# Two-layer compressed interaction network with MLP head over gathered embeddings

A Trainium2 kernel in raw Bass, and a series of changes to it. Each change is traced through the code, then its result is given.

The kernel scores 2048 rows in 16 blocks of 128, each block in two half-steps of eight embedding dimensions. Pool gathers embeddings, PE transposes them into `ps_t`, ACT evacuates them to `emb_t`, and SP stores them in `x_dram` and reloads them as shifted or broadcast tiles. DVE multiplies tiles into the nine-slot ring `prod`; for the products in `SPLIT`, ACT writes a rounded `high`, DVE the remainder `low`, and PE runs three passes of matmuls instead of one. PE accumulates in `acc0` and `acc1`, ACT applies the Relu, DVE sums over the dimensions, and a three-layer MLP for block b - 1 is threaded into block b. Ordering between engines comes from explicit semaphores with running counts, chiefly `made`, `used`, `high_made`, `low_made`, `transposed`, `emb_t_ready` and `x_stored`.

## The inputs

The reference program's inputs, by name, type and shape:

~~~text
dense_ctx: float32 [2048, 16]
ids: int32 [2048, 39]
tbl_0: float32 [1000, 16]
tbl_1: float32 [1000, 16]
tbl_2: float32 [125000, 16]
tbl_3: float32 [12500, 16]
tbl_4: float32 [1250, 16]
tbl_5: float32 [125000, 16]
tbl_6: float32 [12500, 16]
tbl_7: float32 [1250, 16]
tbl_8: float32 [1000, 16]
tbl_9: float32 [1250, 16]
tbl_10: float32 [1000, 16]
tbl_11: float32 [125000, 16]
tbl_12: float32 [1000, 16]
tbl_13: float32 [1250, 16]
tbl_14: float32 [125000, 16]
tbl_15: float32 [125000, 16]
tbl_16: float32 [125000, 16]
tbl_17: float32 [125000, 16]
tbl_18: float32 [1250, 16]
tbl_19: float32 [12500, 16]
tbl_20: float32 [1250, 16]
tbl_21: float32 [1000, 16]
tbl_22: float32 [125000, 16]
tbl_23: float32 [1000, 16]
tbl_24: float32 [1000, 16]
tbl_25: float32 [1250, 16]
tbl_26: float32 [1250, 16]
tbl_27: float32 [1000, 16]
tbl_28: float32 [125000, 16]
tbl_29: float32 [125000, 16]
tbl_30: float32 [1250, 16]
tbl_31: float32 [1000, 16]
tbl_32: float32 [1250, 16]
tbl_33: float32 [125000, 16]
tbl_34: float32 [12500, 16]
tbl_35: float32 [12500, 16]
tbl_36: float32 [125000, 16]
tbl_37: float32 [1000, 16]
tbl_38: float32 [125000, 16]
W_top1: float32 [208, 512]
b_top1: float32 [512]
W_top2: float32 [512, 256]
b_top2: float32 [256]
W_top3: float32 [256, 1]
L0_rec_W0: float32 [1521, 128]
L0_rec_W1: float32 [2496, 128]
~~~

## The kernel

This version passes the check below.

~~~python
import concourse.bass as bass
from concourse import mybir
from contextlib import ExitStack
BATCH, FIELDS, DIM, CH, HALF = 2048, 39, 16, 128, 64
PART = 128
BLOCKS = BATCH // PART
BLOCK_COLS = PART * DIM
STEPS = 2 * BLOCKS
COLS = BLOCK_COLS // 2
DIMS = DIM // 2
BANK = 512
XROWS = 2 * FIELDS
X_BLOCK = XROWS * BLOCK_COLS
SHIFTS = [[34, 14, 30], [8, 5, 1], [15, 28, 30], [11, 0, 9], [33, 2, 24]]
PAIRS0 = [(0, 1), (1, 2), (2, 3), (3, 4), (0, 2), (1, 3), (4, 0)]
K0 = 3 * FIELDS
XT, HT = 5, 4
PAIRS1 = [(t, u) for u in range(HT) for t in range(XT)]
N0, N1 = len(PAIRS0), len(PAIRS1)
L0, L1_EVEN, L1_ODD = 0, 1, 2
COUNT = [N0, N1, N1]
RING = 9
SPLIT = [[1, 3, 4], [2, 7, 9, 12, 14, 16, 18], [2, 4, 7, 9, 12, 14, 16, 18]]
EITHER = sorted(set(SPLIT[L1_EVEN] + SPLIT[L1_ODD]))
WHOLE = [c for c in range(N1) if c not in SPLIT[L1_EVEN] or c not in SPLIT[L1_ODD]]
HIGHS, LOWS = 3, 3
LAG = 2
GROUP = 2
EARLY = 4
SUM_CUR1, MLP1, SUM_DIRECT, MLP2 = 4, 7, 16, 9
def phases(layers, n, k):
    out = []
    for layer in layers:
        out.append((layer, n, k))
        n, k = n + COUNT[layer], k + len(SPLIT[layer])
    return out, n, k
PROLOGUE, N_FIRST, K_FIRST = phases([L0, L0], 0, 0)
BLOCK, n_end, k_end = phases([L1_EVEN, L0, L1_ODD, L0], N_FIRST, K_FIRST)
N_BLOCK, K_BLOCK = n_end - N_FIRST, k_end - K_FIRST
LAST = phases([L1_EVEN, L1_ODD], N_FIRST, K_FIRST)[0]
assert N_BLOCK % RING == 0 and K_BLOCK % HIGHS == K_BLOCK % LOWS == 0
def begins(phase, b):
    _, n, k = phase
    return n + N_BLOCK * b, k + K_BLOCK * b, n % RING, k % (HIGHS * LOWS)
def distance(phase, b, i, slots):
    if isinstance(b, int) and b == 0:
        some, k = PROLOGUE + BLOCK, phase[2] + i
    else:
        some, k = BLOCK + [(layer, n + N_BLOCK, k + K_BLOCK) for layer, n, k in
                           (LAST if phase in LAST[1:] else BLOCK)], phase[2] + i + K_BLOCK
    at = {first + j: n + c for layer, n, first in some for j, c in enumerate(SPLIT[layer])}
    return at[k] - at[k - slots] if k >= slots else 0
def groups(pairs, slot):
    out = []
    for c, (t, u) in enumerate(pairs):
        neighbours = c and pairs[c - 1] == ((t - 1, u - 1) if pairs is PAIRS0 else (t - 1, u))
        if neighbours and len(out[-1]) < GROUP and (slot + c) % RING:
            out[-1].append(c)
        else:
            out.append([c])
    return out
TCH = 5
TLAST = FIELDS * DIM - 4 * PART
H1, H2, CTX = 512, 256, 16
M1, M2 = H1 // PART, H2 // PART
KB = HALF + CTX
def cin_kernel(nc, ids, tables, ctx_t, w0a, w0b, w1, w1s, b1, b2, wt1a, wt1b, wt2, wt3, ident, out):
    fp32, fp32r, u32 = mybir.dt.float32, mybir.dt.float32r, mybir.dt.uint32
    ALU, ACT, AX = mybir.AluOpType, mybir.ActivationFunctionType, mybir.AxisListType
    with ExitStack() as ctx:
        def sb(name, shape, dt=fp32):
            return ctx.enter_context(nc.sbuf_tensor(name, shape, dt))
        def ps(name, shape):
            return ctx.enter_context(nc.psum_tensor(name, shape, fp32))
        def sem(name):
            return ctx.enter_context(nc.semaphore(name))
        x_dram = nc.dram_tensor("x_dram", [BLOCKS * XROWS * BLOCK_COLS], fp32, kind="Internal").ap()
        h_dram = nc.dram_tensor("h_dram", [2, HALF, COLS], fp32, kind="Internal").ap()
        ids_now = sb("ids_now", [PART, FIELDS], u32)
        emb = sb("emb", [PART, FIELDS * DIM])
        emb_t = sb("emb_t", [PART, TCH * PART])
        ident_sb = sb("ident_sb", [PART, PART])
        shift_x = sb("shift_x", [PART, len(SHIFTS), COLS])
        tile_x = sb("tile_x", [PART, 2, XT, COLS])
        tile_h = sb("tile_h", [PART, 2, HT, COLS])
        prod = sb("prod", [PART, RING, COLS])
        high = sb("high", [PART, HIGHS, COLS], fp32r)
        low = sb("low", [PART, LOWS, COLS], fp32r)
        cur0 = sb("cur0", [PART, 2, COLS])
        cur1 = sb("cur1", [PART, 2, COLS])
        w0_sb = sb("w0_sb", [K0, N0, CH])
        w1_sb = sb("w1_sb", [PART, len(WHOLE), CH])
        w0_high = sb("w0_high", [K0, len(SPLIT[L0]), CH], fp32r)
        w0_low = sb("w0_low", [K0, len(SPLIT[L0]), CH], fp32r)
        w1_high = sb("w1_high", [PART, len(EITHER), CH], fp32r)
        w1_low = sb("w1_low", [PART, len(EITHER), CH], fp32r)
        feat_a = sb("feat_a", [PART, PART])
        feat_b = sb("feat_b", [KB, PART])
        wt1a_sb = sb("wt1a_sb", [PART, H1])
        wt1b_sb = sb("wt1b_sb", [KB, H1])
        wt2_sb = sb("wt2_sb", [PART, M1, H2])
        wt3_sb = sb("wt3_sb", [PART, M2])
        b1_sb = sb("b1_sb", [PART, M1])
        b2_sb = sb("b2_sb", [PART, M2])
        hid1 = sb("hid1", [PART, M1, PART])
        hid2 = sb("hid2", [PART, M2, PART])
        y_now = sb("y_now", [1, PART])
        w0b_sb = prod[0:K0, 0, 0:N0 * CH].rearrange("p (c l) -> p c l", c=N0)
        w1s_sb = prod[:, 1:3, :].rearrange("p a (c l) -> p (a c) l", l=CH)[:, 0:len(EITHER), :]
        acc0 = ps("acc0", [PART, COLS])
        acc1 = ps("acc1", [PART, COLS])
        ps_t = ps("ps_t", [PART, 2, BANK])
        ps_m1 = ps("ps_m1", [PART, M1, PART])
        ps_m2 = ps("ps_m2", [PART, BANK])
        ids_in = sem("ids_in")
        first_ids_in = sem("first_ids_in")
        gathers_begun = sem("gathers_begun")
        gathered = sem("gathered")
        first_rows = [sem(f"first_rows_{c}") for c in range(TCH)]
        weights_in = sem("weights_in")
        w0_in = sem("w0_in")
        w0_ready = sem("w0_ready")
        transposed = sem("transposed")
        emb_t_ready = sem("emb_t_ready")
        first_transposed = sem("first_transposed")
        first_emb_t = sem("first_emb_t")
        x_stored = sem("x_stored")
        first_shift = [sem(f"first_shift_{t}") for t in range(len(SHIFTS))]
        shift_loaded = sem("shift_loaded")
        shift_loaded_1 = sem("shift_loaded_1")
        x_tiles_loaded = [sem("x_tiles_loaded_even"), sem("x_tiles_loaded_odd")]
        h_tiles_loaded = [sem("h_tiles_loaded_even"), sem("h_tiles_loaded_odd")]
        first_h = [sem(f"first_h_{u}") for u in range(HT)]
        h_stored = [sem("h_stored_even"), sem("h_stored_odd")]
        made = sem("made")
        used = sem("used")
        high_made = sem("high_made")
        low_made = sem("low_made")
        w1_in = sem("w1_in")
        context_in = sem("context_in")
        weights_high = sem("weights_high")
        weights_low = sem("weights_low")
        cur0_ready = sem("cur0_ready")
        cur1_ready = sem("cur1_ready")
        feat_b_ready = sem("feat_b_ready")
        feat_a_ready = sem("feat_a_ready")
        m1_done = sem("m1_done")
        m2_done = sem("m2_done")
        m3_done = sem("m3_done")
        hid1_ready = sem("hid1_ready")
        hid2_ready = sem("hid2_ready")
        y_ready = sem("y_ready")
        y_stored = sem("y_stored")
        SHIFT_SEM = 16 * 3 * len(SHIFTS)
        X_SEM, H_SEM = 16 * XT, 16 * HT
        XST_SEM, FIRST_XST = 16 * 4, 16 * 2 * TCH
        GATH_SEM = 16 * FIELDS
        block = ctx.enter_context(nc.Block())
        @block.sync
        def _(sp):
            def load_shift(x_at, p, to=shift_x, signals=[shift_loaded] * len(SHIFTS)):
                base = x_at + p * COLS
                for t, shifts in enumerate(SHIFTS):
                    for q, a in enumerate(shifts):
                        src = bass.AP(x_dram.tensor, base + a * BLOCK_COLS,
                                      [[BLOCK_COLS, FIELDS], [1, COLS]])
                        sp.dma_start(to[q * FIELDS:(q + 1) * FIELDS, t, :],
                                     src).then_inc(signals[t], 16)
            def load_x(x_at, p):
                base = x_at + p * COLS
                for t in range(XT):
                    src = bass.AP(x_dram.tensor, base + t * 8 * BLOCK_COLS,
                                  [[0, 16], [BLOCK_COLS, 8], [1, COLS]])
                    sp.dma_start(tile_x[:, p, t, :], src).then_inc(x_tiles_loaded[p], 16)
            def load_h(p, signals=None):
                for u in range(HT):
                    src = bass.AP(h_dram.tensor, p * HALF * COLS + u * 16 * COLS,
                                  [[COLS, 16], [0, 8], [1, COLS]])
                    sp.dma_start(tile_h[:, p, u, :], src
                                 ).then_inc(signals[u] if signals else h_tiles_loaded[p], 16)
            def store_x(x_at, blocks):
                sp.wait_ge(emb_t_ready, blocks)
                for copy in range(2):
                    base = x_at + copy * FIELDS * BLOCK_COLS
                    full = bass.AP(x_dram.tensor, base, [[PART, PART], [PART * PART, 4], [1, PART]])
                    rest = bass.AP(x_dram.tensor, base + 4 * PART * PART, [[PART, TLAST], [1, PART]])
                    sp.dma_start(full, emb_t[:, 0:4 * PART].rearrange("p (c b) -> p c b", c=4)
                                 ).then_inc(x_stored, 16)
                    sp.dma_start(rest, emb_t[0:TLAST, 4 * PART:]).then_inc(x_stored, 16)
            def store_first_x():
                for c in range(TCH):
                    m = PART if c < TCH - 1 else TLAST
                    sp.wait_ge(first_emb_t, c + 1)
                    for copy in range(2):
                        to = bass.AP(x_dram.tensor, copy * FIELDS * BLOCK_COLS + c * PART * PART,
                                     [[PART, m], [1, PART]])
                        sp.dma_start(to, emb_t[0:m, c * PART:(c + 1) * PART]).then_inc(x_stored, 16)
            def load_context(at, blocks):
                if not isinstance(blocks, int) or blocks:
                    sp.wait_ge(m1_done, blocks)
                sp.dma_start(feat_b[HALF:, :], ctx_t[:, bass.ds(at, PART)]).then_inc(context_in, 16)
            def store_h(p, steps):
                sp.wait_ge(cur0_ready, steps)
                sp.dma_start(h_dram[p], cur0[HALF:, p, :]).then_inc(h_stored[p], 16)
            sp.dma_start(ids_now[:, :], ids[:, 0:FIELDS]).then_inc(first_ids_in, 16)
            sp.dma_start(ident_sb[:, :], ident).then_inc(weights_in, 16)
            sp.dma_start(w0_sb[:, :, :], w0a).then_inc(w0_in, 16)
            sp.dma_start(w0b_sb, w0b).then_inc(w0_in, 16)
            sp.dma_start(w1s_sb, w1s).then_inc(w1_in, 16)
            sp.dma_start(w1_sb[:, :, :], w1).then_inc(weights_in, 16)
            sp.dma_start(wt1a_sb[:, :], wt1a).then_inc(weights_in, 16)
            sp.dma_start(wt1b_sb[:, :], wt1b).then_inc(weights_in, 16)
            sp.dma_start(wt2_sb[:, :, :], wt2).then_inc(weights_in, 16)
            sp.dma_start(wt3_sb[:, :], wt3).then_inc(weights_in, 16)
            sp.dma_start(b1_sb[:, :], b1).then_inc(weights_in, 16)
            sp.dma_start(b2_sb[:, :], b2).then_inc(weights_in, 16)
            store_first_x()
            sp.wait_ge(x_stored, FIRST_XST)
            load_shift(0, 0, shift_x, first_shift)
            load_shift(0, 1, tile_x[:, 1], [shift_loaded_1] * len(SHIFTS))
            load_x(0, 0)
            store_h(0, 1)
            sp.wait_ge(h_stored[0], 16)
            load_h(0, first_h)
            store_x(X_BLOCK, 1)
            sp.wait_ge(x_stored, FIRST_XST + XST_SEM)
            def body(b, more_x, more_h):
                value = (lambda v: v if isinstance(v, int) else sp.snap(v))
                x_now, x_next = value(b * X_BLOCK), value((b + 1) * X_BLOCK)
                x_after = value((b + 2) * X_BLOCK)
                stores_odd, stores_even = value(16 * (b + 1)), value(16 * (b + 2))
                relus_odd, relus_even = value(2 * b + 2), value(2 * b + 3)
                emb_blocks, x_stores = value(b + 2), value(FIRST_XST + XST_SEM * (b + 2))
                context_at = value(b * PART)
                store_h(1, relus_odd)
                if more_h:
                    load_shift(x_next, 0)
                sp.wait_ge(h_stored[1], stores_odd)
                load_h(1)
                load_x(x_now, 1)
                if more_h:
                    store_h(0, relus_even)
                    load_shift(x_next, 1)
                    sp.wait_ge(h_stored[0], stores_even)
                    load_h(0)
                    load_x(x_next, 0)
                if more_x:
                    store_x(x_after, emb_blocks)
                    sp.wait_ge(x_stored, x_stores)
                load_context(context_at, b)
            body(0, True, True)
            with sp.Fori(1, BLOCKS - 2) as b:
                body(b, True, True)
            body(BLOCKS - 2, False, True)
            body(BLOCKS - 1, False, False)
        @block.gpsimd
        def _(pool):
            def gather(b, rows_in):
                if isinstance(b, int) and b == 0:
                    pool.wait_ge(first_ids_in, 16)
                else:
                    pool.wait_ge(ids_in, 16 * b)
                pool.sem_inc(gathers_begun, 1)
                for f in range(FIELDS):
                    nc.gpsimd.indirect_dma_start(
                        out=emb[:, f * DIM:(f + 1) * DIM], out_offset=None, in_=tables[f],
                        in_offset=bass.IndirectOffsetOnAxis(ap=ids_now[:, f:f + 1], axis=0),
                    ).then_inc(rows_in(f), 16)
            def load_ids(b):
                pool.dma_start(ids_now[:, :], ids[:, bass.ds(b * FIELDS, FIELDS)]).then_inc(ids_in, 16)
            gather(0, lambda f: first_rows[f // 8])
            for c in range(TCH):
                pool.wait_ge(first_rows[c], 16 * min(8, FIELDS - 8 * c))
            load_ids(1)
            pool.wait_ge(first_transposed, TCH)
            gather(1, lambda f: gathered)
            with pool.Fori(2, BLOCKS) as b:
                pool.wait_ge(gathered, GATH_SEM * (b - 1))
                load_ids(b)
                pool.wait_ge(transposed, b - 1)
                gather(b, lambda f: gathered)
        @block.scalar
        def _(act):
            def relu0(b, p, l0_end, first=False):
                act.wait_ge(used, l0_end)
                if not first:
                    act.wait_ge(feat_b_ready, b)
                    act.wait_ge(h_stored[p], 16 * b)
                nc.scalar.activation(cur0[:, p, :], acc0[:, :], ACT.Relu).then_inc(cur0_ready, 1)
            def relu1(b, p, l1_end, first=False):
                act.wait_ge(used, l1_end)
                if not first:
                    act.wait_ge(feat_a_ready, b)
                nc.scalar.activation(cur1[:, p, :], acc1[:, :], ACT.Relu).then_inc(cur1_ready, 1)
            def evacuate_first():
                for c in range(TCH):
                    m = PART if c < TCH - 1 else TLAST
                    act.wait_ge(first_transposed, c + 1)
                    nc.scalar.activation(emb_t[0:m, c * PART:(c + 1) * PART],
                                         ps_t[0:m, c % 2, c // 2 * PART:(c // 2 + 1) * PART],
                                         ACT.Copy).then_inc(first_emb_t, 1)
            def evacuate(b):
                act.wait_ge(transposed, b)
                act.wait_ge(x_stored, FIRST_XST + XST_SEM * (b - 1))
                nc.scalar.activation(emb_t[:, 0:4 * PART], ps_t[:, 0, :], ACT.Copy)
                nc.scalar.activation(emb_t[0:TLAST, 4 * PART:], ps_t[0:TLAST, 1, 0:PART],
                                     ACT.Copy).then_inc(emb_t_ready, 1)
            def hidden1(b):
                act.wait_ge(m1_done, b + 1)
                for m in range(M1):
                    last = nc.scalar.activation(hid1[:, m, :], ps_m1[:, m, :], ACT.Relu,
                                                bias=b1_sb[:, m:m + 1])
                last.then_inc(hid1_ready, 1)
            def hidden2(b):
                act.wait_ge(m2_done, b + 1)
                for m in range(M2):
                    last = nc.scalar.activation(hid2[:, m, :], ps_m2[:, m * PART:(m + 1) * PART],
                                                ACT.Relu, bias=b2_sb[:, m:m + 1])
                last.then_inc(hid2_ready, 1)
            def score(b):
                act.wait_ge(m3_done, b + 1)
                if not (isinstance(b, int) and b == 0):
                    act.wait_ge(y_stored, 16 * b)
                nc.scalar.activation(y_now[:, :], ps_m2[0:1, 3 * PART:],
                                     ACT.Copy).then_inc(y_ready, 1)
                act.wait_ge(y_ready, b + 1)
                act.dma_start(out[:, bass.ds(b * PART, PART)], y_now[:, :]).then_inc(y_stored, 16)
            def round_high(phase, b, rows=PART, only=None):
                n, k, slot, part = begins(phase, b)
                for i, c in enumerate(SPLIT[phase[0]]):
                    if only is not None and c not in only:
                        continue
                    act.wait_ge(made, n + c + 1)
                    away = distance(phase, b, i, HIGHS)
                    if 0 < away < RING:
                        act.wait_ge(used, n + c + 1 - away)
                    nc.scalar.activation(high[0:rows, (part + i) % HIGHS, :],
                                         prod[0:rows, (slot + c) % RING, :],
                                         ACT.Copy).then_inc(high_made, 1)
            early, late = range(EARLY), range(EARLY, N1)
            evacuate_first()
            round_high(PROLOGUE[0], 0, K0)
            round_high(PROLOGUE[1], 0, K0, range(2))
            relu0(0, 0, N0, True)
            round_high(PROLOGUE[1], 0, K0, range(2, N0))
            evacuate(1)
            act.wait_ge(weights_in, 16 * 8)
            def body(b, more_x, more_h, mlp, first=False):
                even, odd = (BLOCK[0], BLOCK[2]) if more_h else LAST
                round_high(even, b, only=early)
                relu0(b, 1, begins(even, b)[0], first)
                round_high(even, b, only=late)
                if mlp:
                    hidden1(b - 1)
                if more_h:
                    round_high(BLOCK[1], b, K0)
                relu1(b, 0, begins(even, b)[0] + N1, first)
                round_high(odd, b, only=early)
                if more_h:
                    relu0(b + 1, 0, begins(odd, b)[0])
                if more_x:
                    evacuate(b + 2)
                round_high(odd, b, only=late)
                if mlp:
                    hidden2(b - 1)
                if more_h:
                    round_high(BLOCK[3], b, K0)
                relu1(b, 1, begins(odd, b)[0] + N1, first)
                if mlp:
                    score(b - 1)
            body(0, True, True, False, True)
            body(1, True, True, True)
            with act.Fori(2, BLOCKS - 2) as b:
                body(b, True, True, True)
            body(BLOCKS - 2, False, True, True)
            body(BLOCKS - 1, False, False, True)
            hidden1(BLOCKS - 1)
            hidden2(BLOCKS - 1)
            score(BLOCKS - 1)
            act.wait_ge(y_stored, 16 * BLOCKS)
        @block.vector
        def _(dve):
            def multiply(n, slot, group, a, b, rows):
                many = len(group)
                if not (isinstance(n, int) and n + many <= RING):
                    dve.wait_ge(used, n + many - RING)
                nc.vector.tensor_tensor(prod[0:rows, slot:slot + many, :], a, b,
                                        ALU.mult).then_inc(made, many)
            def subtract(phase, b, i, c, newest, rows):
                n, k, slot, part = begins(phase, b)
                dve.wait_ge(high_made, k + i + 1)
                away = distance(phase, b, i, LOWS)
                if away and c - away > newest - RING:
                    dve.wait_ge(used, n + c + 1 - away)
                nc.vector.tensor_tensor(low[0:rows, (part + i) % LOWS, :],
                                        prod[0:rows, (slot + c) % RING, :],
                                        high[0:rows, (part + i) % HIGHS, :].bitcast(fp32),
                                        ALU.subtract).then_inc(low_made, 1)
            def layer(phase, b, pairs, operands, rows, before={}, behind={}):
                n, k, slot, part = begins(phase, b)
                made_here, waiting = 0, list(enumerate(SPLIT[phase[0]]))
                for group in groups(pairs, slot):
                    for c in group:
                        if c in before:
                            before[c]()
                    multiply(n + made_here, (slot + made_here) % RING, group, *operands(group), rows)
                    made_here += len(group)
                    while waiting and (made_here > waiting[0][1] + LAG or made_here == len(pairs)):
                        i, c = waiting.pop(0)
                        subtract(phase, b, i, c, made_here - 1, rows)
                    for c in group:
                        if c in behind:
                            behind[c]()
            def layer0(phase, b, tiles, before={}):
                def operands(group):
                    (t, u), many = PAIRS0[group[0]], len(group)
                    return tiles[0:K0, t:t + many, :], tiles[0:K0, u:u + many, :]
                layer(phase, b, PAIRS0, operands, K0, before)
            def layer1(phase, b, p, before={}, behind={}):
                def operands(group):
                    (t, u), many = PAIRS1[group[0]], len(group)
                    h = tile_h[:, p, u:u + 1, :]
                    return tile_x[:, p, t:t + many, :], h.broadcast_to([PART, many, COLS]) if many > 1 else h
                dve.wait_ge(x_tiles_loaded[p], X_SEM * (b + 1))
                layer(phase, b, PAIRS1, operands, PART, before, behind)
            def sum_dims(cur, feat, ready):
                nc.vector.tensor_reduce(feat, cur.rearrange("l p (d b) -> l b (p d)", d=DIMS),
                                        AX.X, ALU.add).then_inc(ready, 1)
            def sum_direct(b):
                dve.wait_ge(cur0_ready, 2 * b + 2)
                if not (isinstance(b, int) and b == 0):
                    dve.wait_ge(m1_done, b)
                sum_dims(cur0[0:HALF], feat_b[0:HALF, :], feat_b_ready)
            def sum_cur1(b):
                dve.wait_ge(cur1_ready, 2 * b + 2)
                if not (isinstance(b, int) and b == 0):
                    dve.wait_ge(m1_done, b)
                sum_dims(cur1, feat_a[:, :], feat_a_ready)
            dve.wait_ge(w0_in, 32)
            nc.vector.tensor_tensor(w0_sb[:, :, :], w0_sb[:, :, :], w0b_sb, ALU.add).then_inc(w0_ready, 1)
            dve.wait_ge(w0_ready, 1)
            dve.wait_ge(w1_in, 16)
            split_weights = [(w0_sb[:, c, :], w0_high[:, i, :], w0_low[:, i, :])
                             for i, c in enumerate(SPLIT[L0])]
            split_weights += [(w1s_sb[:, i, :], w1_high[:, i, :], w1_low[:, i, :])
                              for i in range(len(EITHER))]
            for weights, w_high, _ in split_weights:
                nc.vector.tensor_copy(w_high, weights).then_inc(weights_high, 1)
            dve.wait_ge(weights_high, len(split_weights))
            for weights, w_high, w_low in split_weights:
                nc.vector.tensor_tensor(w_low, weights, w_high.bitcast(fp32),
                                        ALU.subtract).then_inc(weights_low, 1)
            dve.wait_ge(weights_low, len(split_weights))
            dve.wait_ge(first_shift[0], 16 * 3)
            newest = {}
            for c, tiles in enumerate(PAIRS0):
                newest.setdefault(max(tiles), c)
            layer0(PROLOGUE[0], 0, shift_x,
                   {c: lambda t=t: dve.wait_ge(first_shift[t], 16 * 3) for t, c in newest.items()})
            dve.wait_ge(shift_loaded_1, SHIFT_SEM)
            layer0(PROLOGUE[1], 0, tile_x[:, 1])
            def body(b, more_h, first=False):
                steps = (BLOCK[0], BLOCK[2]) if more_h else LAST
                for p in range(2):
                    behind = {}
                    if p == 0:
                        behind[SUM_DIRECT] = lambda: sum_direct(b)
                        if not first:
                            behind[SUM_CUR1] = lambda: sum_cur1(b - 1)
                    before = {}
                    if isinstance(b, int) and b == 0 and p == 0:
                        for u in range(HT):
                            before[XT * u] = lambda u=u: dve.wait_ge(first_h[u], 16)
                    else:
                        dve.wait_ge(h_tiles_loaded[p], H_SEM * (b + p))
                    layer1(steps[p], b, p, before, behind)
                    if more_h:
                        dve.wait_ge(shift_loaded, SHIFT_SEM * (2 * b + 1 + p))
                        layer0(BLOCK[2 * p + 1], b, shift_x)
            body(0, True, True)
            body(1, True)
            with dve.Fori(2, BLOCKS - 1) as b:
                body(b, True)
            body(BLOCKS - 1, False)
            sum_cur1(BLOCKS - 1)
        @block.tensor
        def _(pe):
            def transpose(b):
                first = isinstance(b, int) and b == 0
                if not first:
                    pe.wait_ge(gathered, GATH_SEM * b)
                    if isinstance(b, int) and b == 1:
                        pe.wait_ge(first_emb_t, TCH)
                    else:
                        pe.wait_ge(emb_t_ready, b - 1)
                for c in range(TCH):
                    m = PART if c < TCH - 1 else TLAST
                    if first:
                        pe.wait_ge(first_rows[c], m)
                        if c >= 2:
                            pe.wait_ge(first_emb_t, c - 1)
                    bank, at = (c % 2, c // 2) if first else (c // 4, c % 4)
                    last = nc.tensor.transpose(ps_t[0:m, bank, at * PART:(at + 1) * PART],
                                               emb[:, c * PART:c * PART + m], ident_sb[:, :])
                    if first:
                        last.then_inc(first_transposed, 1)
                if not first:
                    last.then_inc(transposed, 1)
            def layer(phase, b, acc, whole, w_high, w_low, split, rows, behind={}):
                n, k, slot, part = begins(phase, b)
                for c in range(COUNT[phase[0]]):
                    here = prod[0:rows, (slot + c) % RING]
                    if c in SPLIT[phase[0]]:
                        i, w = SPLIT[phase[0]].index(c), split.index(c)
                        there = high[0:rows, (part + i) % HIGHS]
                        pe.wait_ge(high_made, k + i + 1)
                        passes = [(w_high[:, w, :], there), (w_low[:, w, :], there),
                                  (w_high[:, w, :], low[0:rows, (part + i) % LOWS])]
                    else:
                        pe.wait_ge(made, n + c + 1)
                        passes = [(whole(c), here)]
                    for j, (stationary, moving) in enumerate(passes):
                        if j == 2:
                            pe.wait_ge(low_made, k + i + 1)
                        for half in range(COLS // BANK):
                            cols = slice(half * BANK, (half + 1) * BANK)
                            last = nc.tensor.matmul(acc[:, cols], stationary, moving[:, cols],
                                                    start=(c == 0), stop=(c == COUNT[phase[0]] - 1))
                    last.then_inc(used, 1)
                    if c in behind:
                        behind[c]()
            def layer0(phase, b, steps_before):
                if not isinstance(steps_before, int) or steps_before:
                    pe.wait_ge(cur0_ready, steps_before)
                layer(phase, b, acc0, lambda c: w0_sb[:, c, :], w0_high, w0_low,
                      SPLIT[L0], K0)
            def layer1(phase, b, steps_before, behind):
                if not isinstance(steps_before, int) or steps_before:
                    pe.wait_ge(cur1_ready, steps_before)
                layer(phase, b, acc1, lambda c: w1_sb[:, WHOLE.index(c), :], w1_high, w1_low,
                      EITHER, PART, behind)
            def mlp1(b):
                pe.wait_ge(feat_b_ready, b + 1)
                pe.wait_ge(context_in, 16 * (b + 1))
                if not (isinstance(b, int) and b == 0):
                    pe.wait_ge(hid1_ready, b)
                for m in range(M1):
                    cols = slice(m * PART, (m + 1) * PART)
                    nc.tensor.matmul(ps_m1[:, m, :], wt1b_sb[:, cols], feat_b[:, :],
                                     start=True, stop=False)
                    if m == 0:
                        pe.wait_ge(feat_a_ready, b + 1)
                    last = nc.tensor.matmul(ps_m1[:, m, :], wt1a_sb[:, cols], feat_a[:, :],
                                            start=False, stop=True)
                last.then_inc(m1_done, 1)
            def mlp2(b):
                pe.wait_ge(hid1_ready, b + 1)
                if not (isinstance(b, int) and b == 0):
                    pe.wait_ge(y_ready, b)
                for m in range(M2):
                    for k in range(M1):
                        last = nc.tensor.matmul(ps_m2[:, m * PART:(m + 1) * PART],
                                                wt2_sb[:, k, m * PART:(m + 1) * PART],
                                                hid1[:, k, :], start=(k == 0), stop=(k == M1 - 1))
                last.then_inc(m2_done, 1)
            def mlp3(b):
                pe.wait_ge(hid2_ready, b + 1)
                for k in range(M2):
                    last = nc.tensor.matmul(ps_m2[0:1, 3 * PART:], wt3_sb[:, k:k + 1], hid2[:, k, :],
                                            start=(k == 0), stop=(k == M2 - 1))
                last.then_inc(m3_done, 1)
            pe.wait_ge(weights_in, 16 * 8)
            transpose(0)
            pe.wait_ge(weights_low, len(SPLIT[L0]) + len(EITHER))
            layer0(PROLOGUE[0], 0, 0)
            layer0(PROLOGUE[1], 0, 1)
            transpose(1)
            def body(b, more_x, more_h, mlp, first=False):
                steps = (BLOCK[0], BLOCK[2]) if more_h else LAST
                layer1(steps[0], b, 2 * b, {MLP1: lambda: mlp1(b - 1)} if mlp else {})
                if more_h:
                    layer0(BLOCK[1], b, 2 * b + 2)
                if more_x:
                    transpose(b + 2)
                layer1(steps[1], b, 2 * b + 1, {MLP2: lambda: mlp2(b - 1)} if mlp else {})
                if mlp:
                    mlp3(b - 1)
                if more_h:
                    layer0(BLOCK[3], b, 2 * b + 3)
            body(0, True, True, False, True)
            body(1, True, True, True)
            with pe.Fori(2, BLOCKS - 2) as b:
                body(b, True, True, True)
            body(BLOCKS - 2, False, True, True)
            body(BLOCKS - 1, False, False, True)
            mlp1(BLOCKS - 1)
            mlp2(BLOCKS - 1)
            mlp3(BLOCKS - 1)
def w0_rows():
    import numpy as np
    first = np.full((K0, N0), -1)
    second = np.full((K0, N0), -1)
    seen = set()
    for c, (t, u) in enumerate(PAIRS0):
        for q in range(3):
            for r in range(FIELDS):
                i, j = (r + SHIFTS[t][q]) % FIELDS, (r + SHIFTS[u][q]) % FIELDS
                if (min(i, j), max(i, j)) in seen:
                    continue
                seen.add((min(i, j), max(i, j)))
                first[q * FIELDS + r, c] = i * FIELDS + j
                if i != j:
                    second[q * FIELDS + r, c] = j * FIELDS + i
    assert len(seen) == FIELDS * (FIELDS + 1) // 2
    return first, second
def kernel(**inputs):
    import numpy as np
    import concourse.bacc as bacc
    from concourse.bass_utils import run_bass_kernel_spmd
    def rows_of(w, at):
        padded = np.concatenate([w, np.zeros((1, w.shape[1]), w.dtype)])
        return np.ascontiguousarray(padded[at])
    a = {k: np.asarray(v) for k, v in inputs.items()}
    ids = np.ascontiguousarray(a["ids"].reshape(BLOCKS, PART, FIELDS).transpose(1, 0, 2)).reshape(PART, -1).view(np.uint32)
    w0 = np.concatenate([a["L0_rec_W0"][:, HALF:], a["L0_rec_W0"][:, :HALF]], axis=1)
    first, second = w0_rows()
    r = np.arange(PART)
    w1_at = np.stack([np.where(8 * t + r % 8 < FIELDS, (8 * t + r % 8) * HALF + 16 * u + r // 8, -1)
                      for t, u in PAIRS1], axis=1)
    wt1 = a["W_top1"]
    arrays = {
        "ids": ids,
        "ctx_t": np.ascontiguousarray(a["dense_ctx"].T),
        "w0a": rows_of(w0, first),
        "w0b": rows_of(w0, second),
        "w1": rows_of(a["L0_rec_W1"], w1_at[:, WHOLE]),
        "w1s": rows_of(a["L0_rec_W1"], w1_at[:, EITHER]),
        "b1": np.ascontiguousarray(a["b_top1"].reshape(M1, PART).T),
        "b2": np.ascontiguousarray(a["b_top2"].reshape(M2, PART).T),
        "wt1a": np.ascontiguousarray(wt1[HALF:HALF + CH]),
        "wt1b": np.concatenate([wt1[:HALF], wt1[HALF + CH:]]),
        "wt2": np.ascontiguousarray(a["W_top2"].reshape(M1, PART, H2).transpose(1, 0, 2)),
        "wt3": np.ascontiguousarray(a["W_top3"].reshape(M2, PART).T),
        "ident": np.eye(PART, dtype=np.float32),
    }
    nc = bacc.Bacc("TRN2", target_bir_lowering=False, num_devices=1)
    fed, aps = {}, {}
    for name, x in list(arrays.items()) + [(f"tbl_{f}", a[f"tbl_{f}"]) for f in range(FIELDS)]:
        fed[f"in_{name}"] = x
        aps[name] = nc.dram_tensor(f"in_{name}", x.shape, mybir.dt.from_np(x.dtype), kind="ExternalInput").ap()
    out = nc.dram_tensor("out_y", (1, BATCH), mybir.dt.float32, kind="ExternalOutput").ap()
    tables = [aps.pop(f"tbl_{f}") for f in range(FIELDS)]
    cin_kernel(nc, tables=tables, out=out, **aps)
    got = run_bass_kernel_spmd(nc, [fed], core_ids=[0])
    return got.results[0]["out_y"].reshape(BATCH, 1)
~~~

## The check

Each version is built for the chip and then run in the instruction-level simulator with its race detector on. The run must end, and the outputs must be finite and agree with the reference within bounds. A version can fail by a data race (a PSUM bank conflict among them), a semaphore race, a deadlock, NaN or inf, wrong values, a read of memory that it has not written, or a refusal by the build. The simulator fills memory that was never written with NaN and refuses most reads of bytes that still belong to an earlier tile.

## Change 1, to the kernel above

~~~diff
--- before.py
+++ after.py
@@ -28,6 +28,7 @@
 GROUP = 2
 EARLY = 4
 SUM_CUR1, MLP1, SUM_DIRECT, MLP2 = 4, 7, 16, 9
+NEXT_X = 6
 def phases(layers, n, k):
     out = []
     for layer in layers:
@@ -50,11 +51,11 @@
                            (LAST if phase in LAST[1:] else BLOCK)], phase[2] + i + K_BLOCK
     at = {first + j: n + c for layer, n, first in some for j, c in enumerate(SPLIT[layer])}
     return at[k] - at[k - slots] if k >= slots else 0
-def groups(pairs, slot):
+def groups(pairs, slot, most):
     out = []
     for c, (t, u) in enumerate(pairs):
         neighbours = c and pairs[c - 1] == ((t - 1, u - 1) if pairs is PAIRS0 else (t - 1, u))
-        if neighbours and len(out[-1]) < GROUP and (slot + c) % RING:
+        if neighbours and len(out[-1]) < most and (slot + c) % RING:
             out[-1].append(c)
         else:
             out.append([c])
@@ -222,9 +223,7 @@
             store_h(0, 1)
             sp.wait_ge(h_stored[0], 16)
             load_h(0, first_h)
-            store_x(X_BLOCK, 1)
-            sp.wait_ge(x_stored, FIRST_XST + XST_SEM)
-            def body(b, more_x, more_h):
+            def body(b, more_x, more_h, x_is_stored=True):
                 value = (lambda v: v if isinstance(v, int) else sp.snap(v))
                 x_now, x_next = value(b * X_BLOCK), value((b + 1) * X_BLOCK)
                 x_after = value((b + 2) * X_BLOCK)
@@ -233,11 +232,15 @@
                 emb_blocks, x_stores = value(b + 2), value(FIRST_XST + XST_SEM * (b + 2))
                 context_at = value(b * PART)
                 store_h(1, relus_odd)
-                if more_h:
+                if more_h and x_is_stored:
                     load_shift(x_next, 0)
                 sp.wait_ge(h_stored[1], stores_odd)
                 load_h(1)
                 load_x(x_now, 1)
+                if not x_is_stored:
+                    store_x(X_BLOCK, 1)
+                    sp.wait_ge(x_stored, FIRST_XST + XST_SEM)
+                    load_shift(X_BLOCK, 0)
                 if more_h:
                     store_h(0, relus_even)
                     load_shift(x_next, 1)
@@ -248,7 +251,7 @@
                     store_x(x_after, emb_blocks)
                     sp.wait_ge(x_stored, x_stores)
                 load_context(context_at, b)
-            body(0, True, True)
+            body(0, True, True, False)
             with sp.Fori(1, BLOCKS - 2) as b:
                 body(b, True, True)
             body(BLOCKS - 2, False, True)
@@ -343,15 +346,18 @@
             round_high(PROLOGUE[1], 0, K0, range(2))
             relu0(0, 0, N0, True)
             round_high(PROLOGUE[1], 0, K0, range(2, N0))
-            evacuate(1)
             act.wait_ge(weights_in, 16 * 8)
             def body(b, more_x, more_h, mlp, first=False):
                 even, odd = (BLOCK[0], BLOCK[2]) if more_h else LAST
                 round_high(even, b, only=early)
                 relu0(b, 1, begins(even, b)[0], first)
-                round_high(even, b, only=late)
                 if mlp:
+                    round_high(even, b, only=late)
                     hidden1(b - 1)
+                else:
+                    round_high(even, b, only=range(EARLY, NEXT_X + LAG + 1))
+                    evacuate(1)
+                    round_high(even, b, only=range(NEXT_X + LAG + 1, N1))
                 if more_h:
                     round_high(BLOCK[1], b, K0)
                 relu1(b, 0, begins(even, b)[0] + N1, first)
@@ -396,10 +402,10 @@
                                         prod[0:rows, (slot + c) % RING, :],
                                         high[0:rows, (part + i) % HIGHS, :].bitcast(fp32),
                                         ALU.subtract).then_inc(low_made, 1)
-            def layer(phase, b, pairs, operands, rows, before={}, behind={}):
+            def layer(phase, b, pairs, operands, rows, before={}, behind={}, most=GROUP):
                 n, k, slot, part = begins(phase, b)
                 made_here, waiting = 0, list(enumerate(SPLIT[phase[0]]))
-                for group in groups(pairs, slot):
+                for group in groups(pairs, slot, most):
                     for c in group:
                         if c in before:
                             before[c]()
@@ -411,11 +417,11 @@
                     for c in group:
                         if c in behind:
                             behind[c]()
-            def layer0(phase, b, tiles, before={}):
+            def layer0(phase, b, tiles, before={}, most=GROUP):
                 def operands(group):
                     (t, u), many = PAIRS0[group[0]], len(group)
                     return tiles[0:K0, t:t + many, :], tiles[0:K0, u:u + many, :]
-                layer(phase, b, PAIRS0, operands, K0, before)
+                layer(phase, b, PAIRS0, operands, K0, before, most=most)
             def layer1(phase, b, p, before={}, behind={}):
                 def operands(group):
                     (t, u), many = PAIRS1[group[0]], len(group)
~~~

The change moves `store_x(X_BLOCK, 1)` into SP's `body(0)`, with that body's first `load_shift` now after it, moves `evacuate(1)` in among the `round_high` calls of the first even layer, and gives `groups` a parameter `most`. Two things are to be checked: whether `evacuate(1)` is reached without a circular wait on `transposed`, and whether each `load_shift(X_BLOCK, ...)` follows the full `x_stored` count of its block.

PE still issues `transpose(1)` between `layer0(PROLOGUE[1], 0, 1)` and `body(0)`. It waits for `gathered` at 624 and `first_emb_t` at 5, and the prologue layers before it use only the six roundings that ACT issues ahead of its own `body(0)`. Inside that body ACT rounds product 2, runs `relu0(0, 1)`, then rounds product 7, because `range(EARLY, NEXT_X + LAG + 1)` is 4 to 8. Product 7 needs `made` at 22; its multiply waits for `used` at 14, the end of the prologue. No wait ahead of `evacuate(1)` depends on `transposed`, so there is no circle. `most` defaults to `GROUP`, so grouping is unchanged.

SP's `body(0)` passes `store_h(1, relus_odd)` once `relu0(0, 1)` has run, which stands before `evacuate(1)`. With the flag false it skips the early `load_shift`. The ten first stores add 160 to `x_stored` and the four of `store_x(X_BLOCK, 1)` add 64. The wait is for 224, all of them, and the Trainium skill's page "DMA: Bandwidth & Descriptors" says only the full count means landed data. `load_shift(X_BLOCK, 0)` and `load_shift(x_next, 1)` both follow it.

Verdict: it passes the check.

Result: the version passed the check.

## Change 2, to the kernel above

~~~diff
--- before.py
+++ after.py
@@ -222,9 +222,7 @@
             store_h(0, 1)
             sp.wait_ge(h_stored[0], 16)
             load_h(0, first_h)
-            store_x(X_BLOCK, 1)
-            sp.wait_ge(x_stored, FIRST_XST + XST_SEM)
-            def body(b, more_x, more_h):
+            def body(b, more_x, more_h, x_is_stored=True):
                 value = (lambda v: v if isinstance(v, int) else sp.snap(v))
                 x_now, x_next = value(b * X_BLOCK), value((b + 1) * X_BLOCK)
                 x_after = value((b + 2) * X_BLOCK)
~~~

The change removes `store_x(X_BLOCK, 1)` and the `x_stored` wait after it from SP's opening code, and gives `body` a parameter `x_is_stored` that its code does not read. Two things are to be checked: whether `x_dram` at `X_BLOCK` is written before `load_shift(x_next, 0)` reads it in `body(0)`, and whether `x_stored` reaches every count that `evacuate` and SP's `body` wait for.

`store_first_x()` fills `x_dram` for block 0 only. The one `store_x` call left is `store_x(x_after, emb_blocks)` in `body`, where `x_after` is `(b + 2) * X_BLOCK`, so its targets start at block 2. The region from `X_BLOCK` to `2 * X_BLOCK` has no writer. In `body(0, True, True)`, `store_h(1, relus_odd)` waits for `cur0_ready` at 2, which `relu0(0, 1)` supplies: the `evacuate(1)` ahead of it needs only `transposed` at 1 and `x_stored` at 160. SP then issues `load_shift(x_next, 0)` with `x_next` equal to `X_BLOCK`, and its DMAs read 39 rows of 1024 elements that were never written.

The count is a second fault. `x_stored` stops at 160, while `evacuate(2)` waits for 224 and SP's `store_x` waits for the `emb_t_ready` of 2 that `evacuate(2)` would give. That circle lies later: ACT reaches `evacuate(2)` after `relu0(1, 0)`, which waits for `used` at 41 and so for products made from the `shift_x` just loaded. The unwritten read is met first.

Verdict: it produces NaN or inf.

Result: the version produced NaN or inf.

~~~text
NonfiniteError: x_dram has 39936 nan elements, 100%
~~~

## Change 3, on top of change 1

~~~diff
--- before.py
+++ after.py
@@ -462,7 +462,7 @@
             for c, tiles in enumerate(PAIRS0):
                 newest.setdefault(max(tiles), c)
             layer0(PROLOGUE[0], 0, shift_x,
-                   {c: lambda t=t: dve.wait_ge(first_shift[t], 16 * 3) for t, c in newest.items()})
+                   {c: lambda t=t: dve.wait_ge(first_shift[t], 16 * 3) for t, c in newest.items()}, most=1)
             dve.wait_ge(shift_loaded_1, SHIFT_SEM)
             layer0(PROLOGUE[1], 0, tile_x[:, 1])
             def body(b, more_h, first=False):
@@ -580,10 +580,9 @@
             pe.wait_ge(weights_low, len(SPLIT[L0]) + len(EITHER))
             layer0(PROLOGUE[0], 0, 0)
             layer0(PROLOGUE[1], 0, 1)
-            transpose(1)
             def body(b, more_x, more_h, mlp, first=False):
                 steps = (BLOCK[0], BLOCK[2]) if more_h else LAST
-                layer1(steps[0], b, 2 * b, {MLP1: lambda: mlp1(b - 1)} if mlp else {})
+                layer1(steps[0], b, 2 * b, {MLP1: lambda: mlp1(b - 1)} if mlp else {NEXT_X: lambda: transpose(1)})
                 if more_h:
                     layer0(BLOCK[1], b, 2 * b + 2)
                 if more_x:
~~~

The change makes the first prologue layer multiply one product at a time, and moves PE's `transpose(1)` from before `body(0)` to behind product `NEXT_X` of the first even layer. Two things are to be checked: whether PE reaches `transpose(1)` using only `high`, `low` and `prod` slots made before ACT waits in `evacuate(1)`, and whether `multiply` and `subtract` still wait on `used` wherever a slot is reused with `most=1`.

Before `evacuate(1)` ACT has issued six prologue roundings plus those of even products 2 and 7, so `high_made` can reach 8. Up to product 6 PE meets one split product, 2, which needs `high_made` and `low_made` at 7. DVE subtracts it once five products are made. The multiply of products 5 and 6 waits for `used` at 12, and that of 7 and 8 for 14; the prologue alone gives 14. PE therefore reaches `transpose(1)`, and ACT's rounding of 7 does not need it. The transpose writes `ps_t`, already drained at `first_emb_t` 5, amid an open sum in `acc1`. By the Trainium skill's page "PSUM — Partial Sum Buffer", a starting matmul clears bits only in its own bank.

`PROLOGUE[0]` covers products 0 to 6, so `n + many` is at most 7, within `RING`, and no `prod` slot is reused from an earlier product. `distance` is 0 for its three splits, which take fresh `high` and `low` slots. `made` still totals 7, and ACT waits for 2, 4 and 5. `PROLOGUE[1]` keeps `GROUP`; its group at product 9 waits for `used` at 2, releasing slots 0 and 1.

Verdict: it passes the check.

Result: the version passed the check.

## Change 4, on top of change 3

~~~diff
--- before.py
+++ after.py
@@ -28,6 +28,7 @@
 GROUP = 2
 EARLY = 4
 SUM_CUR1, MLP1, SUM_DIRECT, MLP2 = 4, 7, 16, 9
+NEW_X = 14
 NEXT_X = 6
 def phases(layers, n, k):
     out = []
@@ -251,7 +252,7 @@
                     store_x(x_after, emb_blocks)
                     sp.wait_ge(x_stored, x_stores)
                 load_context(context_at, b)
-            body(0, True, True, False)
+            body(0, True, True)
             with sp.Fori(1, BLOCKS - 2) as b:
                 body(b, True, True)
             body(BLOCKS - 2, False, True)
@@ -346,6 +347,7 @@
             round_high(PROLOGUE[1], 0, K0, range(2))
             relu0(0, 0, N0, True)
             round_high(PROLOGUE[1], 0, K0, range(2, N0))
+            evacuate(1)
             act.wait_ge(weights_in, 16 * 8)
             def body(b, more_x, more_h, mlp, first=False):
                 even, odd = (BLOCK[0], BLOCK[2]) if more_h else LAST
@@ -364,11 +366,13 @@
                 round_high(odd, b, only=early)
                 if more_h:
                     relu0(b + 1, 0, begins(odd, b)[0])
+                round_high(odd, b, only=range(EARLY, MLP2 + LAG + 1))
+                if mlp:
+                    hidden2(b - 1)
+                round_high(odd, b, only=range(MLP2 + LAG + 1, NEW_X + LAG + 1))
                 if more_x:
                     evacuate(b + 2)
-                round_high(odd, b, only=late)
-                if mlp:
-                    hidden2(b - 1)
+                round_high(odd, b, only=range(NEW_X + LAG + 1, N1))
                 if more_h:
                     round_high(BLOCK[3], b, K0)
                 relu1(b, 1, begins(odd, b)[0] + N1, first)
@@ -585,9 +589,10 @@
                 layer1(steps[0], b, 2 * b, {MLP1: lambda: mlp1(b - 1)} if mlp else {NEXT_X: lambda: transpose(1)})
                 if more_h:
                     layer0(BLOCK[1], b, 2 * b + 2)
+                behind = {MLP2: lambda: mlp2(b - 1)} if mlp else {}
                 if more_x:
-                    transpose(b + 2)
-                layer1(steps[1], b, 2 * b + 1, {MLP2: lambda: mlp2(b - 1)} if mlp else {})
+                    behind[NEW_X] = lambda: transpose(b + 2)
+                layer1(steps[1], b, 2 * b + 1, behind)
                 if mlp:
                     mlp3(b - 1)
                 if more_h:
~~~

The change moves `transpose(b + 2)` behind product `NEW_X`, reorders `evacuate` and `hidden2` among the odd layer's roundings, adds an `evacuate(1)` before ACT's `body(0)`, and drops `False` from SP's `body(0)` call. Two things are to be checked: whether `transposed` can reach 1 while ACT waits in the added `evacuate(1)`, and whether `x_dram` at `X_BLOCK` is stored before `load_shift` reads it.

PE's `transpose(1)` stands behind product `NEXT_X`, 6, of the even layer in `body(0)`. Product 2 of that layer is split, and `begins` gives k = 6, so PE waits there for `high_made` at 7. The prologue holds two layers of three split products, so ACT has raised `high_made` to 6 when it meets the added `evacuate(1)`. The seventh rounding is `round_high(even, b, only=early)`, after that call.

The circle closes. ACT waits for `transposed` at 1, which is 0. PE can raise it only after product 6, and stands at product 2 for `high_made` at 7. That increment comes from ACT, behind its own wait. DVE, with five even products made, needs the same 7 in `subtract`. SP stands in `store_h(1, relus_odd)`: `cur0_ready` is 1, and its second increment is `relu0(0, 1)`, also behind ACT's wait.

`x_dram` at `X_BLOCK` is a second fault: with `x_is_stored` true, no line stores it before `load_shift(x_next, 0)`. That load follows SP's blocked `cur0_ready` wait, so it is never issued and the deadlock comes first.

Verdict: it deadlocks.

Result: the version deadlocked.

~~~text
DeadlockException: Deadlock detected!
simulate(): machine quiescent with 41 timeline(s) still parked — deadlock:
  core 0 I-123: parked on SemWait { wait: SyncWait { sync_type: semaphore, id: 142, ant_name: Some("cur0_ready"), wait_mode: sem_ge_imm, wait_value: Some(2), wait_reg: None }, receive_overhead_ns: 0 }
  core 0 I-1494: parked on SemWait { wait: SyncWait { sync_type: semaphore, id: 136, ant_name: Some("high_made"), wait_mode: sem_ge_imm, wait_value: Some(7), wait_reg: None }, receive_overhead_ns: 7 }
  core 0 I-1496: parked on DeviceAcquire { device: Engine { engine: DVE, component: WAIT_STAGE }, role: OTHER, parts: DeviceParts { mask: 65535, mode: 0 } }
  core 0 I-2184: parked on DeviceAcquire { device: Engine { engine: PE, component: WAIT_STAGE }, role: OTHER, parts: DeviceParts { mask: 65535, mode: 0 } }
[cut]
~~~

## Change 5, on top of change 3

~~~diff
--- before.py
+++ after.py
@@ -28,6 +28,7 @@
 GROUP = 2
 EARLY = 4
 SUM_CUR1, MLP1, SUM_DIRECT, MLP2 = 4, 7, 16, 9
+NEW_X = 14
 NEXT_X = 6
 def phases(layers, n, k):
     out = []
@@ -364,11 +365,13 @@
                 round_high(odd, b, only=early)
                 if more_h:
                     relu0(b + 1, 0, begins(odd, b)[0])
+                round_high(odd, b, only=range(EARLY, MLP2 + LAG + 1))
+                if mlp:
+                    hidden2(b - 1)
+                round_high(odd, b, only=range(MLP2 + LAG + 1, NEW_X + LAG + 1))
                 if more_x:
                     evacuate(b + 2)
-                round_high(odd, b, only=late)
-                if mlp:
-                    hidden2(b - 1)
+                round_high(odd, b, only=range(NEW_X + LAG + 1, N1))
                 if more_h:
                     round_high(BLOCK[3], b, K0)
                 relu1(b, 1, begins(odd, b)[0] + N1, first)
@@ -585,9 +588,10 @@
                 layer1(steps[0], b, 2 * b, {MLP1: lambda: mlp1(b - 1)} if mlp else {NEXT_X: lambda: transpose(1)})
                 if more_h:
                     layer0(BLOCK[1], b, 2 * b + 2)
+                behind = {MLP2: lambda: mlp2(b - 1)} if mlp else {}
                 if more_x:
-                    transpose(b + 2)
-                layer1(steps[1], b, 2 * b + 1, {MLP2: lambda: mlp2(b - 1)} if mlp else {})
+                    behind[NEW_X] = lambda: transpose(b + 2)
+                layer1(steps[1], b, 2 * b + 1, behind)
                 if mlp:
                     mlp3(b - 1)
                 if more_h:
~~~

The change moves PE's `transpose(b + 2)` behind product `NEW_X` of the odd layer, and on ACT places `hidden2(b - 1)` and then `evacuate(b + 2)` between parts of that layer's `round_high`. Two things are to be checked: whether PE can reach `transpose(b + 2)` with only the roundings ACT issues before `evacuate(b + 2)`, and whether `m2_done` can arrive with only those issued before `hidden2(b - 1)`.

Let n be the odd layer's first product. Up to product 14 PE needs the roundings of 2, 4, 7, 9, 12 and 14. ACT issues 2 in `early`, 4, 7, 9 in `range(EARLY, MLP2 + LAG + 1)`, which is 4 to 11, and 12, 14, 16 in the range 12 to 16, all before `evacuate(b + 2)`. DVE subtracts product 14 when 17 products are made, and 16 only at 19, so product 18's rounding is not needed. ACT's own waits there go up to `made` at n + 17 and `used` at n + 10; the multiply of 15 and 16 waits for `used` at n + 8. PE passes these before product 14, and `transpose(b + 2)` further needs `emb_t_ready` at b + 1, from the preceding evacuation.

`mlp2(b - 1)` stands behind product 9. Its splits 2, 4, 7 and 9 are rounded before `hidden2(b - 1)`, and DVE subtracts 9 at 12 products made, or 13 in the `LAST` odd layer, where the ring position differs. `mlp2` also waits for `hid1_ready` and `y_ready`, raised by `hidden1(b - 1)` in the even half and `score(b - 2)` in the preceding body. Both waits open.

Verdict: it passes the check.

Result: the version passed the check.

## Change 6, on top of change 1

~~~diff
--- before.py
+++ after.py
@@ -28,6 +28,7 @@
 GROUP = 2
 EARLY = 4
 SUM_CUR1, MLP1, SUM_DIRECT, MLP2 = 4, 7, 16, 9
+NEW_X = 14
 NEXT_X = 6
 def phases(layers, n, k):
     out = []
@@ -364,11 +365,13 @@
                 round_high(odd, b, only=early)
                 if more_h:
                     relu0(b + 1, 0, begins(odd, b)[0])
+                round_high(odd, b, only=range(EARLY, MLP2 + LAG + 1))
+                if mlp:
+                    hidden2(b - 1)
+                round_high(odd, b, only=range(MLP2 + LAG + 1, NEW_X + LAG + 1))
                 if more_x:
                     evacuate(b + 2)
-                round_high(odd, b, only=late)
-                if mlp:
-                    hidden2(b - 1)
+                round_high(odd, b, only=range(NEW_X + LAG + 1, N1))
                 if more_h:
                     round_high(BLOCK[3], b, K0)
                 relu1(b, 1, begins(odd, b)[0] + N1, first)
~~~

The change adds `NEW_X` and splits ACT's later odd-layer `round_high` into three parts, with `hidden2(b - 1)` after the first and `evacuate(b + 2)` after the second. Two things are to be checked: whether `m2_done` can arrive with only the roundings issued before `hidden2(b - 1)`, and whether nothing ACT waits for before `evacuate(b + 2)` depends on the `emb_t_ready` it signals.

PE raises `m2_done` in `mlp2(b - 1)`, behind product 9 of the odd layer. Up to there it needs the roundings of 2, 4, 7 and 9. ACT issues 2 in `early` and the others in `range(EARLY, MLP2 + LAG + 1)`, which is 4 to 11. DVE subtracts 9 at 12 products made, where the last multiply waits for `used` at n + 3; in the `LAST` odd layer it is 13 products and n + 4. `mlp2` itself waits for `hid1_ready`, from `hidden1(b - 1)` in the even half, and `y_ready`, from `score(b - 2)` one body back. `hidden2(b - 1)` is released.

ACT then rounds 12, 14 and 16, which need `made` up to n + 17 and `used` up to n + 10. The waiters for `emb_t_ready` at b + 2 are SP's `store_x(x_after, emb_blocks)` and PE's `transpose` in the next body. SP issues `load_h(1)` and `load_x(x_now, 1)` for this layer before that store, and PE's `transpose(b + 2)`, ahead of the layer, needs `emb_t_ready` no higher than b + 1, and a gather that Pool starts after `transposed` at b + 1. The products therefore flow without it, and `ps_t` stays intact until the delayed evacuation has signalled.

Verdict: it passes the check.

Result: the version passed the check.
